# A change to a kernel

A Trainium2 kernel in raw Bass. Each change is traced through the code before it is run; then its result is given, and at the end why.

## The reference

~~~python
import numpy as np
import jax
import jax.numpy as jnp
def _softmax(x, axis=-1):
    return jax.nn.softmax(x, axis=axis)
def _gelu(x):
    return jax.nn.gelu(x, approximate=True)
def _silu(x):
    return jax.nn.silu(x)
def _sigmoid(x):
    return jax.nn.sigmoid(x)
def _layernorm(x, axis=-1, eps=1e-05):
    m = jnp.mean(x, axis=axis, keepdims=True)
    v = jnp.var(x, axis=axis, keepdims=True)
    return (x - m) / jnp.sqrt(v + eps)
def _scatter_add(tgt, idx, src, axis=0):
    return tgt.at[idx].add(src)
def _segment_sum(src, seg, n):
    return jax.ops.segment_sum(src, seg, n)
kernel_name = 'mk_macaron_d1_jaxref_r8_9c23ff'
def setup_inputs(seed: int=0):
    np.random.seed(seed)
    _w = jnp.asarray
    def _L0_attn_setup():
        import jax, jax.numpy as jnp
        import numpy as np
        HIDDEN = 256
        NUM_HEADS = 16
        HEAD_SIZE = HIDDEN // NUM_HEADS
        SEQ = 256
        BATCH = 2
        def alibi_causal_bias(seq_len: int, num_heads: int) -> jnp.ndarray:
            i = jnp.arange(seq_len)[:, None]
            j = jnp.arange(seq_len)[None, :]
            dist = -(i - j).astype(jnp.float32)
            causal = jnp.where(j > i, -jnp.inf, 0.0)
            base = jnp.where(j > i, 0.0, dist) + causal
            if num_heads <= 8:
                slopes = jnp.asarray([1.0 / 2 ** k for k in range(num_heads)], jnp.float32)
            else:
                slopes = jnp.asarray([1.0 / 2 ** (k / 2) for k in range(num_heads)], jnp.float32)
            return slopes[None, :, None, None] * dist[None, None] * (j <= i)[None, None] + causal[None, None]
        key = jax.random.key(seed)
        ks = jax.random.split(key, 3)
        sd = 1.0 / np.sqrt(HIDDEN)
        return {'x': jax.random.normal(ks[0], (BATCH, SEQ, HIDDEN), jnp.float32), 'Wqkv': jax.random.normal(ks[1], (HIDDEN, 3 * HIDDEN), jnp.float32) * sd, 'bqkv': jnp.zeros((3 * HIDDEN,), jnp.float32), 'Wo': jax.random.normal(ks[2], (HIDDEN, HIDDEN), jnp.float32) * sd, 'bo': jnp.zeros((HIDDEN,), jnp.float32)}
    _L0_attn_in = _L0_attn_setup()
    def _L0_ffn_setup():
        import jax, jax.numpy as jnp
        import numpy as np
        ALPHA = 1.702
        LIMIT = 7.0
        EPS = 1e-05
        TOP_K = 4
        key = jax.random.key(seed)
        ks = jax.random.split(key, 8)
        B, S, H, I, E = (2, 64, 256, 256, 16)
        return {'x': jax.random.normal(ks[0], (B, S, H), jnp.float32), 'norm_w': jnp.ones((H,), jnp.float32), 'gate_w': jax.random.normal(ks[1], (E, H), jnp.float32) * 0.02, 'gate_b': jax.random.normal(ks[2], (E,), jnp.float32) * 0.02, 'w1': jax.random.normal(ks[3], (E, 2 * I, H), jnp.float32) * 0.02, 'b1': jax.random.normal(ks[4], (E, 2 * I), jnp.float32) * 0.02, 'w2': jax.random.normal(ks[5], (E, H, I), jnp.float32) * 0.02, 'b2': jax.random.normal(ks[6], (E, H), jnp.float32) * 0.02}
    _L0_ffn_in = _L0_ffn_setup()
    _d = {'L0_attn_x': _L0_attn_in['x'], 'L0_attn_Wqkv': _L0_attn_in['Wqkv'], 'L0_attn_bqkv': _L0_attn_in['bqkv'], 'L0_attn_Wo': _L0_attn_in['Wo'], 'L0_attn_bo': _L0_attn_in['bo'], 'L0_ffn_norm_w': _L0_ffn_in['norm_w'], 'L0_ffn_gate_w': _L0_ffn_in['gate_w'], 'L0_ffn_gate_b': _L0_ffn_in['gate_b'], 'L0_ffn_w1': _L0_ffn_in['w1'], 'L0_ffn_b1': _L0_ffn_in['b1'], 'L0_ffn_w2': _L0_ffn_in['w2'], 'L0_ffn_b2': _L0_ffn_in['b2']}
    _x0 = _d['L0_attn_x']
    _d['L0_attn_x'] = jax.random.normal(jax.random.fold_in(jax.random.key(seed), 1), (4, 512, 256), dtype=_x0.dtype)
    del _x0
    return _d
def reference(L0_attn_x, L0_attn_Wqkv, L0_attn_bqkv, L0_attn_Wo, L0_attn_bo, L0_ffn_norm_w, L0_ffn_gate_w, L0_ffn_gate_b, L0_ffn_w1, L0_ffn_b1, L0_ffn_w2, L0_ffn_b2):
    def _L0_attn_ref(x, Wqkv, bqkv, Wo, bo):
        import jax, jax.numpy as jnp
        import numpy as np
        HIDDEN = 256
        NUM_HEADS = 16
        HEAD_SIZE = HIDDEN // NUM_HEADS
        SEQ = 256
        BATCH = 2
        def alibi_causal_bias(seq_len: int, num_heads: int) -> jnp.ndarray:
            i = jnp.arange(seq_len)[:, None]
            j = jnp.arange(seq_len)[None, :]
            dist = -(i - j).astype(jnp.float32)
            causal = jnp.where(j > i, -jnp.inf, 0.0)
            base = jnp.where(j > i, 0.0, dist) + causal
            if num_heads <= 8:
                slopes = jnp.asarray([1.0 / 2 ** k for k in range(num_heads)], jnp.float32)
            else:
                slopes = jnp.asarray([1.0 / 2 ** (k / 2) for k in range(num_heads)], jnp.float32)
            return slopes[None, :, None, None] * dist[None, None] * (j <= i)[None, None] + causal[None, None]
        b, s, h = x.shape
        scale = 1.0 / np.sqrt(HEAD_SIZE)
        qkv = x @ Wqkv + bqkv
        q, k, v = jnp.split(qkv, 3, axis=-1)
        def heads(t):
            return t.reshape(b, s, NUM_HEADS, HEAD_SIZE).transpose(0, 2, 1, 3)
        q, k, v = (heads(q), heads(k), heads(v))
        scores = jnp.einsum('bhid,bhjd->bhij', q, k) * scale
        scores = scores + alibi_causal_bias(s, NUM_HEADS)
        attn = jax.nn.softmax(scores, axis=-1)
        out = jnp.einsum('bhij,bhjd->bhid', attn, v)
        out = out.transpose(0, 2, 1, 3).reshape(b, s, NUM_HEADS * HEAD_SIZE)
        return out @ Wo + bo
    def _L0_ffn_ref(x, norm_w, gate_w, gate_b, w1, b1, w2, b2):
        import jax, jax.numpy as jnp
        import numpy as np
        ALPHA = 1.702
        LIMIT = 7.0
        EPS = 1e-05
        TOP_K = 4
        B, S, H = x.shape
        M = B * S
        E = gate_w.shape[0]
        xf = x.reshape(M, H)
        t = xf * jax.lax.rsqrt(jnp.mean(xf * xf, axis=-1, keepdims=True) + EPS) * norm_w
        logits = t @ gate_w.T + gate_b
        vals, idx = jax.lax.top_k(logits, TOP_K)
        gates_k = jax.nn.softmax(vals, axis=-1)
        G = jnp.zeros((M, E), x.dtype).at[jnp.arange(M)[:, None], idx].set(gates_k)
        h = jnp.einsum('mh,eoh->emo', t, w1) + b1[:, None, :]
        a = jnp.minimum(h[..., ::2], LIMIT)
        b = jnp.clip(h[..., 1::2], -LIMIT, LIMIT)
        act = a * jax.nn.sigmoid(ALPHA * a) * (b + 1.0)
        y = jnp.einsum('emi,edi->emd', act, w2) + b2[:, None, :]
        delta = jnp.einsum('me,emd->md', G, y)
        return x + delta.reshape(B, S, H)
    x = L0_attn_x
    x = x + 0.5 * _L0_ffn_ref(_layernorm(x, axis=-1), L0_ffn_norm_w, L0_ffn_gate_w, L0_ffn_gate_b, L0_ffn_w1, L0_ffn_b1, L0_ffn_w2, L0_ffn_b2)
    x = x + _L0_attn_ref(_layernorm(x, axis=-1), L0_attn_Wqkv, L0_attn_bqkv, L0_attn_Wo, L0_attn_bo)
    x = x + 0.5 * _L0_ffn_ref(_layernorm(x, axis=-1), L0_ffn_norm_w, L0_ffn_gate_w, L0_ffn_gate_b, L0_ffn_w1, L0_ffn_b1, L0_ffn_w2, L0_ffn_b2)
    return x
_drawn_inputs = setup_inputs
def setup_inputs(seed=0):
    import zlib
    import numpy as np
    out = dict(_drawn_inputs(seed))
    spreads = {'L0_attn_bqkv': (0.0, 0.1), 'L0_attn_bo': (0.0, 0.1), 'L0_ffn_norm_w': (1.0, 0.6)}
    factors = {'L0_ffn_gate_w': 3.579,
     'L0_ffn_gate_b': 8.0,
     'L0_ffn_w1': 3.303,
     'L0_ffn_b1': 8.0,
     'L0_ffn_w2': 3.209,
     'L0_ffn_b2': 8.0}
    for name, (base, spread) in spreads.items():
        noise = np.random.default_rng([zlib.crc32(name.encode()), seed]).standard_normal(out[name].shape)
        drawn = base * np.exp(spread * noise) if base else spread * noise
        out[name] = jnp.asarray(drawn.astype(out[name].dtype))
    for name, factor in factors.items():
        out[name] = (out[name] * factor).astype(out[name].dtype)
    return out
~~~

## The kernel

This version passes the check below. Parts that the changes do not touch are left out, as marked.

~~~python
import math
import concourse.bass as bass
from concourse import mybir
from contextlib import ExitStack
f32 = mybir.dt.float32
f16 = mybir.dt.float16
bf16 = mybir.dt.bfloat16
u32 = mybir.dt.uint32
i32 = mybir.dt.int32
ALU = mybir.AluOpType
ACT = mybir.ActivationFunctionType
AX = mybir.AxisListType
P = 128
B, SEQ, H = 4, 512, 256
T = B * SEQ
NT = T // P
TPB = SEQ // P
HC = H // P
E, K, INNER = 16, 4, 256
SLOTS = 79
REGION = T + P
ROW = H + E
GELU_LIMIT = 7.0 / (1.0 + math.exp(-1.702 * 7.0))
HEADS, D = 16, 16
HG = P // 32
# ... lines 26 to 32 left out
def build(nc, x, wqkv, bias_qk, bv, wo, bo, query_rows, key_rows, norm_w, gate_w, gate_b, w1, b1, w2, b2, out):
# ... lines 34 to 48 left out
    def chained(eng, s, start=0):
        count = [start]
        def step(instruction):
            count[0] += 1
            instruction.then_inc(s, 1)
            eng.wait_ge(s, count[0])
# ... lines 55 to 63 left out
    def rsqrt(dve, step, out_, var, shifted, root, newton, to_root, rooted, value):
        dve.tensor_scalar(shifted, var, EPS, None, ALU.add).then_inc(to_root, 1)
# ... lines 66 to 71 left out
    with ctx:
        x_rows = [nc.dram_tensor(f"x_rows{m}", ((E + 1) * REGION, ROW), u32, kind="Internal").ap() for m in range(2)]
        y_rows = [nc.dram_tensor(f"y_rows{m}", (K * T, H), f32, kind="Internal").ap() for m in range(2)]
        X = keep("X", [P, NT, H])
# ... lines 76 to 79 left out
        ones16 = keep("ones16", [P, P], f16)
        ident = keep("ident", [P, P])
        ident16 = keep("ident16", [P, P], f16)
        before = keep("before", [P, P], f16)
# ... lines 84 to 87 left out
        region = keep("region", [P, E])
        kth = keep("kth", [P, K])
        tok = keep("tok", [P, NT])
        place = keep("place", [P, 1])
        pad = keep("pad", [P, ROW], u32)
        banks = ctx.enter_context(nc.psum_tensor("banks", [P, 8, 512], f32))
        bank = [banks[:, i, :] for i in range(8)]
        bank16 = [b[:, :].bitcast(f16) for b in bank]
        def moe(m):
            with ExitStack() as own:
                def tmp(name, shape, dt=f32):
                    return own.enter_context(nc.sbuf_tensor(f"{name}_m{m}", shape, dt))
                ev = lambda name: sem(f"{name}_{m}")
                NU, NR, NX, NY, NS = 4, 8, 8, 4, 6
# ... lines 102 to 119 left out
                logits = tmp("logits", [P, NT, E])
                top = tmp("top", [P, NT, 8])
                topi = tmp("topi", [P, NT, 8], u32)
                topf = tmp("topf", [P, TPB, K])
                ex = tmp("ex", [P, NT, K])
                total = tmp("total", [P, NT])
                gate = tmp("gate", [P, NT, K])
                chosen = tmp("chosen", [P, TPB, K, E])
                work = tmp("work", [P, TPB, K, E])
# ... lines 129 to 134 stand in the diff
                tiles = tmp("tiles", [P, E])
                end = tmp("end", [P, E])
                ones_e = tmp("ones_e", [P, E])
# ... lines 138 to 142 left out
                rows = tmp("rows", [P, NX, 2 * H], f16)
                goal = tmp("goal", [P, NX, 1], u32)
# ... lines 145 to 154 left out
                bias_raw = rows[:, :, :].rearrange("p c n -> p (c n)").bitcast(f32)[:, 0:2 * INNER + H]
                scattered = [ev(f"scattered{c}") for c in range(NR)]
                loaded = [ev(f"rows_loaded{c}") for c in range(NX)]
# ... lines 158 to 166 stand in the diff
                    return stage[j % NS][:, N1:].rearrange("p (k n) -> p k n", k=2)
                with nc.Block() as block:
                    @block.sync
                    def _(sp):
                        def load_weights(j):
                            if j >= NS:
# ... lines 173 to 188 stand in the diff
                                         .rearrange("(p c) -> p c", p=P)[:, 0:1],
                                         allow_slow_non_contiguous=True).then_inc(loaded[c], 16)
                        def load_back(n):
                            for k in range(K):
                                src = y_rows[m][k * T + n * SEQ:k * T + (n + 1) * SEQ, :]
                                sp.dma_start(back[:, n % 2, k], src.rearrange("(t p) h -> p t h", p=P))\
                                  .then_inc(y_back[n], 16)
                        if m == 0:
                            for n in range(B):
# ... lines 198 to 209 left out
                        sp.dma_start(x_rows[m][E * REGION:E * REGION + (E - 1) * P, :].rearrange("(i p) c -> p i c", p=P),
                                     pad[:, :].unsqueeze(1).broadcast_to([P, E - 1, ROW])).then_inc(ev("idle_made"), 16)
                        if m == 0:
# ... lines 213 to 223 stand in the diff
                            if n >= 2:
                                sp.wait_ge(ev("combined"), n - 1)
                            load_back(n)
                        if m == 1:
                            for n in range(B):
# ... lines 229 to 231 left out
                            sp.wait_ge(ev("out_stored"), 16 * B)
                    @block.gpsimd
                    def _(pool):
                        if m == 0:
                            made = ev("constants")
                            pool.memset(ident[:, :], 0.0).then_inc(made, 1)
                            pool.memset(ones16[:, :], 1.0).then_inc(made, 1)
# ... lines 239 to 250 left out
                            pool.memset(pad[:, 0:H], 0).then_inc(later_made, 1)
                            pool.iota(pad[:, H:].bitcast(i32), [[0, E]], K * T, 1).then_inc(later_made, 1)
# ... lines 253 to 258 left out
                            for nth_, at in enumerate((0, -32)):
# ... lines 260 to 262 left out
                        for i in range(NT):
                            pool.wait_ge(ev("row_hi"), i + 1)
                            pool.wait_ge(ev("row_to"), i // TPB + 1)
# ... lines 266 to 275 stand in the diff
                            pool.wait_ge(ev("y"), n + 1)
                            pool.indirect_dma_start(y_rows[m], bass.IndirectOffsetOnAxis(ap=goal[:, c, :], axis=0),
                                                    y[:, n % NY, :], None, bounds_check=K * T - 1, oob_is_err=False).then_inc(y_stored[n % NY], 16)
                    @block.tensor
                    def _(pe):
                        def turn_u(i):
# ... lines 282 to 284 left out
                            for k in range(HC):
                                mm = pe.transpose(bank[i % 2][:, k * P:(k + 1) * P], u[:, i % NU, k * P:(k + 1) * P],
                                                  ident[:, :])
                            mm.then_inc(ev("u_turned"), 1)
                        def gate_product(i):
# ... lines 290 to 292 left out
                            for k in range(HC):
                                mm = pe.matmul(bank[2 + i % 2][:, 0:E], uT[:, i % 2, k, :], gatew[:, k, :],
                                               start=(k == 0), stop=(k == HC - 1))
                            mm.then_inc(ev("gate_product"), 1)
                        def rank(g):
                            pe.wait_ge(ev("mask"), g + 1)
                            if g:
                                pe.wait_ge(ev("pos"), g)
# ... lines 301 to 310 stand in the diff
                                               ones16[:, :],
                                               mask16[:, g * TPB + t:g * TPB + t + 1, :].broadcast_to([P, rest, E]),
                                               start=False, stop=(t == TPB - 2), skip_group_check=True)
# ... lines 314 to 323 stand in the diff
                            if n >= 2:
                                pe.wait_ge(ev("rT"), n - 1)
                            for q in range(4):
                                mm = pe.transpose(bank16[n % 2][:, q * P:(q + 1) * P], rows[:, c, q * P:(q + 1) * P],
                                                  ident16[:, :])
                            mm.then_inc(ev("turned"), 1)
                        def expert(n):
                            return pe.value_load(slot_tab[0:1, 2, n:n + 1], min_val=0, max_val=E - 1)
                        def up(n, e):
# ... lines 333 to 340 left out
                            for k in range(HC):
                                for r, w in PRODUCTS:
                                    mm = pe.matmul(o, rT[:, n % 2, 2 * r + k, :], w1s[:, bass.ds(e, 1), k, w, :], start=False,
                                                   stop=(k == HC - 1 and w == 1))
                            mm.then_inc(ev("up"), 1)
                        def turn_h(n):
# ... lines 347 to 349 left out
                            for q in range(4):
                                mm = pe.transpose(bank16[4 + n % 2][:, q * P:(q + 1) * P], hs[:, n % 2, q, :],
                                                  ident16[:, :])
                            mm.then_inc(ev("h_turned"), 1)
                        def down(n, e):
# ... lines 355 to 360 left out
                            for k in range(2):
                                for r, w in PRODUCTS:
                                    mm = pe.matmul(o, hT[:, n % 2, 2 * r + k, :], w2s[:, bass.ds(e, 1), k, w, :],
                                                   start=False, stop=(k == 1 and w == 1))
                            mm.then_inc(ev("down"), 1)
# ... lines 366 to 376 left out
                        for a in range(3):
                            mm = pe.transpose(bank[6][0:1, a * P:(a + 1) * P], slot[:, a:a + 1], ident[:, :])
                        mm.then_inc(ev("slot_turned"), 1)
# ... lines 380 to 399 left out
                    def _(act):
# ... lines 401 to 422 left out
                        def y_out(n):
# ... lines 424 to 426 left out
                            act.activation(y[:, n % NY, :], bank[6 + n % 2][:, 0:H], ACT.Copy).then_inc(ev("y"), 1)
                        act.preload_act_table_set("natural_log_exp_and_others")
                        split = 0
                        for g in range(B):
# ... lines 431 to 451 left out
                                act.activation(bias[0:64, :], bias_raw[0:64, :], ACT.Copy).then_inc(ev("bias_hi"), 1)
                            if m == 0:
# ... lines 454 to 459 stand in the diff
                            if s < SLOTS:
                                gelu(s)
# ... lines 462 to 471 left out
                    def _(dve):
                        step = chained(dve, ev("steps"))
                        def lo_split(j):
# ... lines 475 to 477 left out
                            dve.scalar_tensor_tensor(w2s[:, j, :, 1, :], view2(j), WS, w2s[:, j, :, 0, :],
                                                     ALU.mult, ALU.subtract).then_inc(ev("lo_split"), 1)
# ... lines 480 to 505 left out
                        def centre(i):
# ... lines 507 to 510 left out
                            dve.scalar_tensor_tensor(u[:, i % NU, :], X[:, i, :], mv[:, i, 0:1], normw[:, :],
                                                     ALU.subtract, ALU.mult).then_inc(ev("u"), 1)
                        def row_lo(i):
                            dve.wait_ge(ev("u"), i + 1)
                            dve.wait_ge(ev("row_hi"), i + 1)
                            dve.scalar_tensor_tensor(row16[:, i % NR, H:2 * H], u[:, i % NU, :], scale16[:, i:i + 1],
                                                     row16[:, i % NR, 0:H], ALU.mult, ALU.subtract).then_inc(ev("row_lo"), 1)
                        def logits_out(i):
                            g, t = i // TPB, i % TPB
                            dve.wait_ge(ev("gate_product"), i + 1)
                            dve.scalar_tensor_tensor(logits[:, i, :], bank[2 + i % 2][:, 0:E], norm[:, g, 1, t:t + 1],
                                                     gateb[:, :], ALU.mult, ALU.add).then_inc(ev("logits"), 1)
                        def choose(g):
# ... lines 524 to 530 left out
                            dve.tensor_tensor(ex[:, some, :], top[:, some, 0:K], top[:, some, 0:1].broadcast_to([P, TPB, K]),
                                              ALU.subtract).then_inc(ev("to_exp"), 1)
# ... lines 533 to 538 left out
                            step(dve.tensor_tensor(work[:, :, :, :], chosen[:, :, :, :],
                                                   kth[:, :].unsqueeze(1).unsqueeze(3).broadcast_to([P, TPB, K, E]),
                                                   ALU.mult))
                            step(dve.tensor_reduce(nth[:, :, :], work[:, :, :, :].rearrange("p t k e -> p t e k"),
                                                   AX.X, ALU.add))
                            dve.tensor_scalar(mask16[:, some, :], nth[:, :, :], 1.0, None, ALU.min).then_inc(ev("mask"), 1)
# ... lines 545 to 548 left out
                            dve.scalar_tensor_tensor(row[:, c:c + TPB, H:].bitcast(i32), nth[:, :, :], float(T),
                                                     tok[:, some].unsqueeze(2).broadcast_to([P, TPB, E]),
                                                     ALU.mult, ALU.add)
                        def locate(g):
# ... lines 553 to 559 stand in the diff
                                                   pos[:, :, :].unsqueeze(2).broadcast_to([P, TPB, K, E]), ALU.mult))
# ... lines 561 to 566 stand in the diff
                            step(dve.tensor_reduce(total[:, some], ex[:, some, :], AX.X, ALU.add))
                            step(dve.tensor_scalar(total[:, some], total[:, some], 2.0 * S * WS, None, ALU.mult))
                            step(dve.reciprocal(total[:, some], total[:, some]))
# ... lines 570 to 579 stand in the diff
                            step(dve.tensor_tensor_scan(end[:, :], ones_e[:, :], tiles[:, :], 0.0, ALU.mult, ALU.add))
                            step(dve.tensor_scalar(passed[:, :], end[:, :], place[:, 0:1], None, ALU.is_le))
                            step(dve.tensor_tensor(skipped[:, :], passed[:, :], tiles[:, :], ALU.mult))
                            step(dve.tensor_reduce(slot[:, 2:3], passed[:, :], AX.X, ALU.add))
                            step(dve.tensor_reduce(first_tile[:, :], skipped[:, :], AX.X, ALU.add))
                            step(dve.tensor_tensor(first_tile[:, :], place[:, :], first_tile[:, :], ALU.subtract))
                            step(dve.tensor_scalar(first_tile[:, :], first_tile[:, :], float(P), None, ALU.mult))
                            step(dve.scalar_tensor_tensor(slot[:, 0:1], slot[:, 2:3], float(REGION), first_tile[:, :],
                                                          ALU.mult, ALU.add))
                            step(dve.tensor_scalar(slot[:, 2:3], slot[:, 2:3], E - 1.0, None, ALU.min))
                            step(dve.tensor_scalar(slot[:, 1:2], slot[:, 0:1], float(ROW), float(H), ALU.mult, ALU.add))
                            dve.tensor_tensor(slot[:, 1:2], slot[:, 1:2], slot[:, 2:3], ALU.add).then_inc(ev("slot"), 1)
# ... lines 592 to 607 left out
                        def h_lo(n):
# ... lines 609 to 611 left out
                            dve.tensor_tensor(hs[:, n % 2, 2:4, :], h[:, n % 2, :].rearrange("p (k n) -> p k n", k=2),
                                              hs[:, n % 2, 0:2, :], ALU.subtract).then_inc(ev("h_lo"), 1)
# ... lines 614 to 622 left out
                        def combine(n):
                            dve.wait_ge(y_back[n], 64)
                            for k in range(K):
                                for t in range(TPB):
# ... lines 627 to 631 left out
                                    add = dve.scalar_tensor_tensor(X[:, i, :], back[:, n % 2, k, t, :], gate[:, i, k:k + 1],
                                                                   X[:, i, :], ALU.mult, ALU.add)
                                    add.then_inc(ev("summed"), 1)
# ... lines 635 to 637 left out
                        if m == 0:
                            dve.wait_ge(ev("inputs_loaded"), 48)
                        split = 0
# ... lines 641 to 646 stand in the diff
                            for i in tiles_of:
                                centre(i)
                            for i in tiles_of:
# ... lines 650 to 652 left out
                            if g + 1 < B:
                                moments(g + 1)
                            if m == 0 and g == 0:
                                dve.wait_ge(ev("b_loaded"), 64)
                                dve.tensor_scalar(bias_raw[0:64, 0:INNER], bias_raw[0:64, 0:INNER], TS, None, ALU.mult)
                                dve.tensor_scalar(bias_raw[0:64, INNER:2 * INNER], bias_raw[0:64, INNER:2 * INNER], TS, TS,
                                                  ALU.mult, ALU.add)
# ... lines 660 to 688 left out
        def attention():
            with ExitStack() as own:
                def tmp(name, shape, dt=f32, where=own):
                    return where.enter_context(nc.sbuf_tensor(name, shape, dt))
# ... lines 693 to 695 left out
                DV = D + 1
# ... lines 697 to 707 left out
                with ExitStack() as mine:
# ... lines 709 to 726 left out
                    def _(sp):
# ... lines 728 to 748 left out
                        for j in range(2):
                            sp.wait_ge(stored[j], B * 96)
# ... lines 751 to 766 left out
                    def _(dve):
# ... lines 768 to 772 left out
                        dve.wait_ge(s("moments"), NT)
# ... lines 774 to 776 left out
                        dve.memset(bank[6][:, :], 1.0).then_inc(s("banks_filled"), 1)
# ... lines 778 to 781 left out
                        for b in range(B):
                            if b:
                                dve.wait_ge(s("z_turned"), b * HC)
                            for t in range(TPB):
                                i = b * TPB + t
                                dve.tensor_scalar(z[:, t, :], X[:, i, :], mv[:, i, 0:1], rz[:, i:i + 1],
                                                  ALU.subtract, ALU.mult).then_inc(s("z"), 1)
# ... lines 789 to 792 left out
                            for n in range(4):
# ... lines 794 to 796 left out
                                dve.tensor_scalar(value[:, n % 2, :], bank[2 + n % 2][:, :], 1.0 / WS, bqk[:, n:n + 1],
                                                  ALU.mult, ALU.add).then_inc(s("value"), 1)
# ... lines 799 to 806 left out
                    def _(act):
# ... lines 808 to 811 left out
                        for b in range(B):
                            for k in range(HC):
                                act.wait_ge(s("z_turned"), b * HC + k + 1)
                                act.activation(zT[:, 0, k, :], bank[k][:, :], ACT.Copy).then_inc(s("zT_hi"), 1)
# ... lines 816 to 821 left out
                    def _(pe):
                        PRODUCTS = ((0, 0), (0, 1), (1, 0))
                        for b in range(B):
                            for k in range(HC):
                                if k == 0 and b:
                                    pe.wait_ge(s("zT_lo"), b * HC)
                                for t in range(TPB):
                                    if k == 0:
                                        pe.wait_ge(s("z"), b * TPB + t + 1)
                                    mm = pe.transpose(bank[k][:, t * P:(t + 1) * P], z[:, t, k * P:(k + 1) * P],
                                                      ident[:, :])
                                mm.then_inc(s("z_turned"), 1)
                            if b == 0:
                                pe.wait_ge(s("w_lo"), 1)
                            for n in range(4):
# ... lines 837 to 840 left out
                                for k in range(HC):
                                    for r, w in PRODUCTS:
                                        mm = pe.matmul(bank[2 + n % 2][:, :], w16[:, w, k, n * P:(n + 1) * P],
                                                       zT[:, r, k, :], start=(k == 0 and r == 0 and w == 0),
                                                       stop=(k == HC - 1 and r == 1))
                                mm.then_inc(s("qk_product"), 1)
                            for t in range(TPB):
                                if b * TPB + t >= 2:
                                    pe.wait_ge(s("v"), b * TPB + t - 1)
                                for k in range(HC):
                                    for r, w in PRODUCTS:
                                        mm = pe.matmul(bank[4 + t % 2][:, 0:H], zT[:, r, k, t * P:(t + 1) * P],
                                                       w16[:, w, k, 2 * H:], start=(k == 0 and r == 0 and w == 0),
                                                       stop=(k == HC - 1 and r == 1))
                                mm.then_inc(s("v_product"), 1)
                NU, U, KS, NO = B * QG, HG * TPB, 2 * TPB, 5
# ... lines 857 to 876 left out
                with nc.Block() as block:
# ... lines 878 to 927 left out
                    def _(pe):
# ... lines 929 to 939 left out
                        def turn_max(n):
# ... lines 941 to 945 left out
                            for i in range(TPB):
                                mm = pe.transpose(bank[7][0:HG, i * P:(i + 1) * P], mx[:, n % 2, i, :], ident[:, :])
                            mm.then_inc(s("max_turned"), 1)
                        def score_k(n, k):
# ... lines 950 to 958 left out
                            for half in range(2):
                                pe.matmul(o[half][:, 0:W], stacks[1][rows[half], pair, j * P:(j + 1) * P],
                                          stacks[0][rows[half], pair, j * P:], start=True, stop=False,
                                          skip_group_check=True)
                            for half in range(2):
                                pe.matmul(o[half][:, 0:HALF], row_of[2 * half][rows[half], :],
                                          later_than[2 * half][rows[half], 0:HALF], start=False, stop=False,
                                          skip_group_check=True)
                            for half in range(2):
                                mm = pe.matmul(o[half][:, 0:P], row_of[1 - half][rows[half], :],
                                               later_than[1 - half][rows[half], :], start=False, stop=True,
                                               skip_group_check=True)
                            mm.then_inc(s("scores_k"), 1)
                        def weigh(n, j):
# ... lines 973 to 977 left out
                            for c in range(HG):
                                mm = pe.matmul(bank[6][32 * c:32 * c + DV, j * P:], v_near[:, n % 2, j, c, :],
                                               probs[j][:, c, :], start=(j == 0), stop=(j == TPB - 1),
                                               tile_position=(0, 32 * c), skip_group_check=True)
                            mm.then_inc(s("weighed"), 1)
# ... lines 983 to 989 left out
                        def project_out(b, pair):
# ... lines 991 to 994 left out
                            for t in (2 * pair, 2 * pair + 1):
                                for g in range(QG):
                                    mm = pe.matmul(bank[7][:, t % 2 * H:(t % 2 + 1) * H],
                                                   oT[:, (b * QG + g) % NO, t * P:(t + 1) * P],
                                                   wos[:, g, :], start=(g == 0), stop=(g == QG - 1),
                                                   skip_group_check=True)
                            mm.then_inc(s("out_product"), 1)
# ... lines 1002 to 1028 left out
                    def _(act):
# ... lines 1030 to 1035 left out
                        def exp(n, k):
# ... lines 1037 to 1040 left out
                            first = 2 + k % 2 * 2
                            act.activation(probs[j][:, 2 * pl:2 * pl + 2, :], banks[:, first:first + 2, 0:SEQ - j * P],
                                           ACT.Exp, scale=0.25).then_inc(s("exp"), 1)
                        def copy_o(n):
# ... lines 1045 to 1047 left out
                            act.activation(oT[:, n % NO, :], bank[6][:, :], ACT.Copy).then_inc(s("o_copied"), 1)
# ... lines 1049 to 1058 left out
                    def _(dve):
                        def take_max(n, u):
# ... lines 1061 to 1067 left out
                            dve.tensor_tensor_reduce(junk[:, (n * U + u) % 3, 0:W], bank[u % 2][:, 0:W], maskq[:, SEQ - W:], 1.0, -3e38,
                                                     ALU.add, ALU.max, mx[:, n % 2, i, c:c + 1]).then_inc(s("max"), 1)
# ... lines 1070 to 1104 left out
def kernel(L0_attn_x, L0_attn_Wqkv, L0_attn_bqkv, L0_attn_Wo, L0_attn_bo, L0_ffn_norm_w, L0_ffn_gate_w,
# ... lines 1106 to 1122 left out
    place, start = np.arange(SEQ) % P, np.arange(SEQ) // P * P
# ... lines 1124 to 1163 left out
~~~

## The check

Each version is built for the chip and then run in the instruction-level simulator with its race detector on. The run must end, and the outputs must be finite and agree with the reference within bounds. A version can fail by a data race, a semaphore race, a deadlock, NaN or inf, wrong values, a read of memory that it has not written, or a refusal by the build. The simulator fills memory that was never written with NaN and refuses most reads of bytes that still belong to an earlier tile. The race detector takes semaphore waits and drains, with what follows from them, as order. Queue order serves between TensorE's matmuls and transposes, except in the row-tile case below; on another engine it does not order a compute instruction's write after an earlier compute instruction's read, whatever the distance. It also counts as data races, when nothing orders them, two engines on one PSUM bank and 32-partition quadrant, reads included; two matmuls from different row tiles of one tiling mode into one bank and quadrant; and two Pool instructions in which different Q7 cores both read or both write the same 16 partitions, the cores being counted from each operand's start partition. A wait on an engine's compute instruction covers its earlier compute instructions. Most reads of SBUF or PSUM bytes last written under another tensor's name are refused, padding included.

## Change 1, to the kernel above

~~~diff
--- before.py
+++ after.py
@@ -129,6 +129,7 @@
                 nth = tmp("nth", [P, TPB, E])
                 mask16 = tmp("mask16", [P, NT, E], f16)
                 pos = tmp("pos", [P, TPB, E])
+                base = tmp("base", [P, B + 1, E])
                 row_to = tmp("row_to", [P, NT, K], u32)
                 pad_at = tmp("pad_at", [P, E], u32)
                 count = tmp("count", [P, E], i32)
@@ -158,9 +159,7 @@
                 y_stored = [ev(f"y_stored{c}") for c in range(NY)]
                 w_loaded = [ev(f"w_loaded{j}") for j in range(NS)]
                 y_back = [ev(f"y_back{n}") for n in range(B)]
-                PADS = (1, 2, 4, 8, 16)
-                padded = [ev(f"padded{j}") for j in range(len(PADS))]
-                pad_group = lambda e: next(j for j, last in enumerate(PADS) if e < last)
+                padded = [ev(f"padded{e}") for e in range(E)]
                 def view1(j):
                     return stage[j % NS][:, 0:N1].rearrange("p (k n) -> p k n", k=HC)
                 def view2(j):
@@ -173,16 +172,18 @@
                                 sp.wait_ge(ev("lo_split"), j - NS + 1)
                             sp.dma_start(stage[j % NS][:, 0:N1], w1[j]).then_inc(w_loaded[j % NS], 16)
                             sp.dma_start(stage[j % NS][:, N1:], w2[j]).then_inc(w_loaded[j % NS], 16)
-                        def load_rows(n):
-                            c = n % NX
+                        def place_of(n):
                             row0 = sp.value_load(slot_tab[0:1, 0, n:n + 1], min_val=0, max_val=E * REGION + (E - 2) * P)
                             cell = sp.value_load(slot_tab[0:1, 1, n:n + 1], min_val=0,
                                                  max_val=(E * REGION + (E - 2) * P + 1) * ROW - 1)
+                            return row0, cell
+                        def load_rows(n, row0, cell):
+                            c = n % NX
                             if n >= NX:
                                 sp.wait_ge(ev("turned"), n - NX + 1)
                                 sp.wait_ge(y_stored[(n - NX) % NY], (n - NX) // NY * 16 + 16)
-                            if n < E and n in (0,) + PADS:
-                                sp.wait_ge(padded[pad_group(n)], 16 * (PADS[pad_group(n)] - n))
+                            if n < E:
+                                sp.wait_ge(padded[n], 16)
                             sp.dma_start(rows[:, c, :], x_rows[m].bitcast(f16)[bass.ds(row0, P), 0:2 * H]).then_inc(loaded[c], 16)
                             cells = x_rows[m].rearrange("r c -> (r c)")
                             sp.dma_start(goal[:, c, :], cells[bass.ds(cell, P * ROW)]
@@ -213,11 +214,12 @@
                             for j in range(E):
                                 load_weights(j)
                         sp.wait_ge(ev("slot_tab"), 1)
+                        places = [place_of(n) for n in range(4)]
                         sp.wait_ge(ev("idle_made"), 16)
                         for c in range(NR):
                             sp.wait_ge(scattered[c], NT // NR * K * 16)
                         for n in range(SLOTS):
-                            load_rows(n)
+                            load_rows(n, *(places[n] if n < 4 else place_of(n)))
                         for c in range(NY):
                             sp.wait_ge(y_stored[c], (SLOTS - c + NY - 1) // NY * 16)
                         for n in range(B):
@@ -266,10 +268,6 @@
                             for k in range(K):
                                 pool.indirect_dma_start(x_rows[m], bass.IndirectOffsetOnAxis(ap=row_to[:, i, k:k + 1], axis=0),
                                                         row[:, i % NR, :], None).then_inc(scattered[i % NR], 16)
-                        pool.wait_ge(ev("pad_at"), 1)
-                        for e in range(E):
-                            pool.indirect_dma_start(x_rows[m], bass.IndirectOffsetOnAxis(ap=pad_at[:, e:e + 1], axis=0),
-                                                    pad[:, :], None).then_inc(padded[pad_group(e)], 16)
                         for n in range(SLOTS):
                             c = n % NX
                             pool.wait_ge(loaded[c], 32 * (n // NX) + 32)
@@ -301,10 +299,6 @@
                             flat = mask16[:, g * TPB:(g + 1) * TPB, :].rearrange("p t e -> p (t e)")
                             pe.matmul(bank[4][:, 0:TPB * E], before[:, :], flat, start=True, stop=False,
                                       skip_group_check=True)
-                            for i in range(g * TPB):
-                                pe.matmul(bank[4][:, 0:TPB * E].rearrange("p (t e) -> p t e", e=E), ones16[:, :],
-                                          mask16[:, i:i + 1, :].broadcast_to([P, TPB, E]), start=False, stop=False,
-                                          skip_group_check=True)
                             for t in range(TPB - 1):
                                 rest = TPB - 1 - t
                                 mm = pe.matmul(bank[4][:, (t + 1) * E:TPB * E].rearrange("p (t e) -> p t e", e=E),
@@ -314,10 +308,9 @@
                             mm.then_inc(ev("ranks"), 1)
                             for t in range(TPB):
                                 i = g * TPB + t
-                                mm = pe.matmul(bank[5][:, 0:E], ones16[:, :], mask16[:, i, :], start=(i == 0),
-                                               stop=(i == NT - 1), skip_group_check=True)
-                            if g == B - 1:
-                                mm.then_inc(ev("counts"), 1)
+                                mm = pe.matmul(bank[5][:, g * E:(g + 1) * E], ones16[:, :], mask16[:, i, :], start=(t == 0),
+                                               stop=(t == TPB - 1), skip_group_check=True)
+                            mm.then_inc(ev("counts"), 1)
                         def turn_rows(n):
                             c = n % NX
                             pe.wait_ge(loaded[c], 32 * (n // NX) + 32)
@@ -454,6 +447,11 @@
                                 for _ in range(SPLITS[g]):
                                     hi_split(split)
                                     split += 1
+                        act.preload_act_table_set("gelu_apprx_sigmoid_and_others")
+                        act.wait_ge(ev("pad_at"), 1)
+                        for e in range(E):
+                            first = act.value_load(pad_at[0:1, e:e + 1], min_val=0, max_val=(E - 1) * REGION + T)
+                            act.dma_start(x_rows[m][bass.ds(first, P), :], pad[:, :]).then_inc(padded[e], 16)
                         rows_out(0)
                         rows_out(1)
                         for s in range(SLOTS + 2):
@@ -553,7 +551,7 @@
                             some = slice(g * TPB, (g + 1) * TPB)
                             dve.wait_ge(ev("ranks"), g + 1)
                             dve.tensor_tensor(pos[:, :, :], bank[4][:, 0:TPB * E].rearrange("p (t e) -> p t e", e=E),
-                                              region[:, :].unsqueeze(1).broadcast_to([P, TPB, E]), ALU.add)\
+                                              base[:, g, :].unsqueeze(1).broadcast_to([P, TPB, E]), ALU.add)\
                                .then_inc(ev("pos"), 1)
                             dve.wait_ge(ev("pos"), g + 1)
                             step(dve.tensor_tensor(work[:, :, :, :], chosen[:, :, :, :],
@@ -561,6 +559,8 @@
                             with nc.allow_low_precision("whole numbers"):
                                 dve.tensor_reduce(row_to[:, some, :], work[:, :, :, :], AX.X, ALU.add)\
                                    .then_inc(ev("row_to"), 1)
+                            dve.wait_ge(ev("counts"), g + 1)
+                            step(dve.tensor_tensor(base[:, g + 1, :], base[:, g, :], bank[5][:, g * E:(g + 1) * E], ALU.add))
                         def weigh(g):
                             some = slice(g * TPB, (g + 1) * TPB)
                             dve.wait_ge(ev("exps"), g + 1)
@@ -570,10 +570,10 @@
                             step(dve.tensor_tensor(gate[:, some, :], ex[:, some, :],
                                                    total[:, some].unsqueeze(2).broadcast_to([P, TPB, K]), ALU.mult))
                         def slots():
-                            dve.wait_ge(ev("counts"), 1)
-                            step(dve.tensor_scalar(count[:, :], bank[5][:, 0:E], P - 1.0, None, ALU.add))
-                            dve.scalar_tensor_tensor(pad_at[:, :], bank[5][:, 0:E], place[:, 0:1], region[:, :],
-                                                     ALU.add, ALU.add).then_inc(ev("pad_at"), 1)
+                            step(dve.scalar_tensor_tensor(count[:, :], base[:, B, :], P - 1.0, region[:, :],
+                                                          ALU.add, ALU.subtract))
+                            dve.tensor_scalar(pad_at[:, :], base[:, B, :], place[:, 0:1], None, ALU.add)\
+                               .then_inc(ev("pad_at"), 1)
                             step(dve.tensor_scalar(count[:, :], count[:, :], 7, None, ALU.arith_shift_right))
                             step(dve.tensor_copy(tiles[:, :], count[:, :]))
                             step(dve.tensor_scalar(tiles[:, :], tiles[:, :], 1.0, None, ALU.max))
@@ -641,6 +641,7 @@
                         moments(0)
                         if m == 0:
                             dve.wait_ge(ev("constants"), 9)
+                        step(dve.tensor_copy(base[:, 0, :], region[:, :]))
                         for g in range(B):
                             tiles_of = range(g * TPB, (g + 1) * TPB)
                             normalise(g)
~~~

### Trace

1. Hunks in order.
   - New tile `base` [P, 5, 16] f32, 320 bytes per partition.
   - `padded` goes from 5 semaphores to 16.
   - `load_rows` takes preloaded registers and waits `padded[n]` for n < 16.
   - SP preloads 4 slot places.
   - Pool loses its pad scatters and its wait on `pad_at`.
   - `rank` loses the matmuls over earlier groups. Counts go to `bank[5][:, g*E:(g+1)*E]`, with `counts` incremented for each group.
   - ACT preloads a table set, waits `pad_at`, and issues 16 plain DMAs from `pad`.
   - `locate` adds `base[:, g, :]` and then extends `base`.
   - `slots` reads `base[:, B, :]`.
   - DVE copies `region` into `base[:, 0, :]`.

2. Are the ranks the same numbers? Before, bank 4 held the rank over all earlier tiles, and `region` was added. Now bank 4 holds only the group's own rank. `base[g]` is `region` plus the counts of groups 0 to g-1. For g=0, base = region. For g=1, base = region + counts(0). For g=3, base = region + counts(0..2). The `before` matmul with `start=True` writes columns 0:64, so the later `start=False` matmuls on columns 16:64, 32:64 and 48:64 accumulate onto written elements. The last t is 2, which matches `stop=(t == TPB - 2)`. The sums agree and stay below 2^24.

3. Do four accumulation groups in bank 5 destroy one another? At g=1, `start=(t == 0)` clears has_written over the whole bank. The Trainium skill's PSUM page says that only bits are cleared and data stays. Group 0 has stopped, and nothing adds to its columns 0:16 again. At t=1..3 the current group's columns have their bits set and accumulate. The highest column is 64 of 512.

4. Can PE write bank 5 for g+1 while DVE reads bank 5 for g? The columns are disjoint, but the bank and quadrants are the same, so an order is needed. `rank(g+1)` waits `pos` >= g+1, and that increment comes before the DVE read in `locate(g)`, so `pos` gives no order. It also waits `mask` >= g+2, raised in `choose(g+1)`. The DVE call order is left out. However, `chosen` is one buffer without a group index. `locate(g)` multiplies `chosen` by `pos`, while the mask of g+1 comes from `chosen` of g+1. The whole of `locate(g)` must therefore precede `choose(g+1)` for the unchanged code to be right. The new read is wrapped in `step`, which waits for its completion, so the mask of g+1 follows it. For g=0, the `base[1]` write finishes, then mask reaches 2, then PE writes columns 16:32. The order holds for g=0, 1 and 2, and g=3 has no successor rank. Reuse of bank 5 by `turn_h` comes only after slot work that follows `locate(3)` on DVE.

5. Can the `counts` wait hang? PE increments `ranks` and then runs four count matmuls with no wait between. DVE waits `counts` >= g+1 after `ranks` >= g+1, and the values 1, 2, 3, 4 are met. Bank 4 is read by `pos` while PE writes bank 5, which are different banks.

6. Is `base` written before each read? `step(dve.tensor_copy(base[:, 0, :], region[:, :]))` precedes the loop, and every extension is stepped. Who orders `region` itself? It is a Pool constant whose writing line is left out. The copy stands after `dve.wait_ge(ev("constants"), 9)`, but the use has moved earlier than `locate(0)`. Whether `region` is among those nine or in the `later_made` group cannot be read from the printed lines. In m=1 it is long finished.

7. `slots`: `count = base + 127 - region` is the total plus 127, as before. `pad_at = base + place` is region + total + p, as before. Both stay exact on conversion. `pad_at` increments on its own instruction, and the increment covers the write that ACT loads.

8. ACT pads: `pad_at[0:1, e:e+1]` reads partition 0. The old scatter sent `pad[p]` to row base+place[p]; the new DMA sends it to first+p, which is the same if place is the partition number, as its use as a slot index in `slots` shows. The maximum is 15*2176 + 2048 = 34688, equal to `max_val`. The end is 34816 = 16*2176, which is inside the expert regions. Scatters fill rows below the total, so the writes are disjoint. The idle rows begin at 34816.

9. Does ACT's read of `pad` follow Pool's memset and iota? Pool used to issue these DMAs itself; now only `pad_at` is waited for. Pool writes `pad` before its scatter loop. `row16` has NR=8 slots and NT=16 tiles, so rewriting slot 0 at i=8 must wait `scattered[0]`, on ACT for the hi half and on DVE for `row`. Those wait lines are left out, but the ring needs them. A scatter's increment carries the waits that Pool passed before it, so if a left-out one covers the pad writes, ACT or DVE has passed them before `pad_at`.

10. SP: slot n holds an expert no greater than n, since `tiles` is at least 1. Waiting `padded[0]` to `padded[n]` in sequence covers every such expert: n=0 needs expert 0, n=7 at most 7, and n>=16 follows all sixteen waits. Each semaphore gets one DMA of 16, so no wait mixes increments. The scatter waits remain. Preloading happens after `slot_tab` >= 1 and holds eight registers.

11. Does ACT waiting on `pad_at` form a cycle? The wait stands after ACT's whole g loop. `slots` depends on `counts` and `locate`, which need ACT work from that loop only. `rows_out(0)` needs rows that SP loads after the pads, which ACT issues first. Pool goes straight to `loaded`. No cycle shows. The new table set matches the GELU form in use, and copies appear in every set.

12. Resources: eleven more semaphores for each `moe`, against the 256 on the core, of which some are reserved; the total cannot be formed. `base` adds 320 bytes.

13. Forecast: the riskiest new access is the DVE read of bank 5 beside the next count matmuls, closed by the `mask` wait together with the single `chosen` buffer. What remains is the unseen writer of `region`, then the semaphore total. The printed lines point to a pass.

Verdict before the run: it passes the check (chance of passing: 79 in 100).

### Result

The version passed the check. It also gave the right result on a Trainium2 chip.

## Why change 1 passed

A near version produced NaN or inf:

~~~text
NonfiniteError: x_rows0 has 43008 nan elements, 65.625%
~~~

From that version to this one (the hunks that bear on the fault; 9 others are left out):

~~~diff
--- before.py
+++ after.py
@@ -159,7 +160,5 @@
                 w_loaded = [ev(f"w_loaded{j}") for j in range(NS)]
                 y_back = [ev(f"y_back{n}") for n in range(B)]
-                PADS = (1, 2, 4, 8, 16)
-                padded = [ev(f"padded{j}") for j in range(len(PADS))]
-                pad_group = lambda e: next(j for j, last in enumerate(PADS) if e < last)
+                padded = [ev(f"padded{e}") for e in range(E)]
                 def view1(j):
                     return stage[j % NS][:, 0:N1].rearrange("p (k n) -> p k n", k=HC)
@@ -174,12 +173,16 @@
                             sp.dma_start(stage[j % NS][:, 0:N1], w1[j]).then_inc(w_loaded[j % NS], 16)
                             sp.dma_start(stage[j % NS][:, N1:], w2[j]).then_inc(w_loaded[j % NS], 16)
-                        def load_rows(n):
-                            c = n % NX
+                        def place_of(n):
                             row0 = sp.value_load(slot_tab[0:1, 0, n:n + 1], min_val=0, max_val=E * REGION + (E - 2) * P)
                             cell = sp.value_load(slot_tab[0:1, 1, n:n + 1], min_val=0,
                                                  max_val=(E * REGION + (E - 2) * P + 1) * ROW - 1)
+                            return row0, cell
+                        def load_rows(n, row0, cell):
+                            c = n % NX
                             if n >= NX:
                                 sp.wait_ge(ev("turned"), n - NX + 1)
                                 sp.wait_ge(y_stored[(n - NX) % NY], (n - NX) // NY * 16 + 16)
+                            if n < E:
+                                sp.wait_ge(padded[n], 16)
                             sp.dma_start(rows[:, c, :], x_rows[m].bitcast(f16)[bass.ds(row0, P), 0:2 * H]).then_inc(loaded[c], 16)
                             cells = x_rows[m].rearrange("r c -> (r c)")
@@ -450,4 +448,9 @@
                                     hi_split(split)
                                     split += 1
+                        act.preload_act_table_set("gelu_apprx_sigmoid_and_others")
+                        act.wait_ge(ev("pad_at"), 1)
+                        for e in range(E):
+                            first = act.value_load(pad_at[0:1, e:e + 1], min_val=0, max_val=(E - 1) * REGION + T)
+                            act.dma_start(x_rows[m][bass.ds(first, P), :], pad[:, :]).then_inc(padded[e], 16)
                         rows_out(0)
                         rows_out(1)
~~~

The change could most easily break at the tail rows of each expert's last tile. `load_rows` reads the first 512 f16 values of each of 128 rows, but scatters fill only as many as tokens chose that expert. The version now fills the rest from ACT: `act.dma_start(x_rows[m][bass.ds(first, P), :], pad[:, :]).then_inc(padded[e], 16)`, with `first` loaded after `act.wait_ge(ev("pad_at"), 1)`. SP's `sp.wait_ge(padded[n], 16)` orders each read behind it. Slot n holds an expert no greater than n, because every expert gets at least one tile, so the waits passed so far cover it.

The near version keeps Pool's wait on `pad_at` but has neither a pad write nor a wait on `padded`. Its message fits a read of `rows` from `x_rows0`: 128 × 512 f16 values are 65536, and 43008 of them are 65.625%, exactly 84 rows of 512. Likely one tile held 44 scattered rows and 84 rows that nothing had written. The deciding rule is the check's own: never-written memory is NaN. The moved ranks rest on another line: `step(...)` around the `base[:, g + 1, :]` update completes the bank 5 read before the next mask.

The trace in hindsight. The forecast was right. Steps 8 and 10 decide it: the pad rows are written by ACT and each read follows the matching `padded` wait.

Step 4 took the DVE call order from the single `chosen` buffer, step 6 could not see the writer of `region`, and step 9 inferred the ring waits. Step 11 relied on left-out ACT lines for the GELU form, and step 12 could not total the semaphores. The pass settles in the simulator that `region` is written before the copy, that the build finds enough semaphores, and that no reported race arises on bank 5 or `pad`. The final weighing ranked bank 5 as riskiest; the near run exposed the padding instead, which steps 8 to 10 had closed.

To carry over. When padding writes move to another queue, check that every row of a whole-tile read is still written, and that each tile's first read waits for the pad DMA of every expert it can hold.
